# A change to a kernel

A Trainium2 kernel in raw Bass. Each change is traced through the code before it is run; then its result is given, and at the end why.

## The inputs

From the reference program:

~~~python
kernel_name = 'mk_xattn_ffn_d2_seqx_r8_2553f0'
~~~

The reference program's inputs, by name, type and shape:

~~~text
x: float32 [16, 64, 256]
ctx_512: float32 [16, 64, 64]
L0_ffn_router_w: float32 [8, 256]
L0_ffn_gate_w: float32 [8, 512, 256]
L0_ffn_up_w: float32 [8, 512, 256]
L0_ffn_down_w: float32 [8, 256, 512]
L1_xattn_Wq: float32 [2048, 256]
L1_xattn_w_kc_q: float32 [16, 128, 192]
L1_xattn_w_kc_kv: float32 [16, 128, 64]
L1_xattn_W_qr: float32 [16, 192, 64]
L1_xattn_W_kr: float32 [16, 64, 64]
L1_xattn_Wo: float32 [256, 2048]
L1_ffn_weight: float32 [256, 256]
L1_ffn_scale: float32 [256]
L1_ffn_expert_masks: float32 [32, 256, 256]
L1_ffn_router_w: float32 [32, 256]
~~~

## The kernel

This version passes the check below. Parts that the changes do not touch are left out, as marked.

~~~python
from contextlib import ExitStack
import numpy as np
import concourse.bass as bass
from concourse import mybir
F32, F32R, BF16, I32, U32 = mybir.dt.float32, mybir.dt.float32r, mybir.dt.bfloat16, mybir.dt.int32, mybir.dt.uint32
ALU, ACT, AX = mybir.AluOpType, mybir.ActivationFunctionType, mybir.AxisListType
P = 128
NT = 8
H = 256
S = 64
NPAIR = 16
NKV = 8
HD = 8
KVW = 2 * 2 * 4 * S
KV_TILE = KVW + 2 * NKV * 2 * (HD + 1)
EPS = 1e-5
MAGIC = 1.5 * 2.0 ** 23
NE = 8
FF = 512
NBLK = 24
XROW = 258
# ... lines 22 to 31 left out
NU = NH // 2
KD = 128
QD = 192
# ... lines 35 to 40 stand in the diff
C_W = C_QCOS + 3 * 2 * S
Q_SCALE = float(np.float32(1.0) / np.sqrt(np.float32(HD)))
class Chain:
    def __init__(self, eng, sem):
        self.eng, self.sem, self.base, self.n = eng, sem, 0, 0
    def __call__(self, ins):
        self.n += 1
        ins.then_inc(self.sem, 1)
# ... lines 49 to 55 left out
class Routing:
    def __init__(self, sb, s, n_e, n_blk, choices):
        n = choices * NT
        self.n_e, self.n_blk, self.choices = n_e, n_blk, choices
        self.logits = sb(f"logits{s}", [P, NT, n_e])
        self.top = sb(f"top{s}", [P, NT, 8])
        self.top_i = sb(f"top_i{s}", [P, NT, 8], U32)
# ... lines 63 to 66 left out
        self.counts = sb(f"counts{s}", [P, 3, n_e])
        self.counts_i = sb(f"counts_i{s}", [P, 2, n_e], I32)
# ... lines 69 to 75 stand in the diff
def build(nc, x, ctx_in, cst_in, sel_in, kv_in, router_w, ffn_w, fold_in, rot_in,
          weight_t, scale, masks_t, router_dt, out):
    with ExitStack() as ctx:
        places = {}
        place = [SBUF_BASE]
        def sb(name, shape, dt=F32):
            n = int(np.prod(shape[1:])) * (2 if dt == BF16 else 4)
            at = place[0]
            place[0] = (at + n + 31) // 32 * 32
            places[name] = at
            return nc.alloc_sbuf_tensor_at(name, shape, dt, offset=at)
        def over(name, base, shape, dt):
            return nc.alloc_sbuf_tensor_at(name, shape, dt, offset=places[base])
        def sem(name):
            return ctx.enter_context(nc.semaphore(name))
        bank = [ctx.enter_context(nc.psum_tensor(f"bank{i}", [P, 512], F32)) for i in range(8)]
        X = sb("X", [P, NT, H])
        ctx_sb = sb("ctx_sb", [P, 3 * NT, S])
        ctxn, ctx2 = ctx_sb[:, 0:NT], ctx_sb[:, NT:]
        cst = sb("cst", [P, C_W])
        ident = sb("ident", [P, P], BF16)
        stats = sb("stats", [P, NT, 6])
        mv = sb("mv", [P, NT, 2])
        var = sb("var", [P, NT])
        half_bits = sb("half_bits", [P, NT], I32)
        rstd = sb("rstd", [P, NT])
        root_tmp = sb("root_tmp", [P, 2, NT])
        identf = sb("identf", [P, P])
        ones = sb("ones", [P, P])
        ones_b = sb("ones_b", [P, P], BF16)
        before = sb("before", [P, P], BF16)
        before_e = sb("before_e", [NE_D, NE_D])
# ... lines 108 to 113 stand in the diff
        kvr2 = sb("kvr2", [P, 2 * NT, S])
        kvrT = sb("kvrT", [P, NT * P])
# ... lines 116 to 122 left out
        W = sb("W", [P, NE, 3, 4 * H], BF16)
        r_raw = sb("r_raw", [NE, H])
        rT = sb("rT", [P, 2, NE])
        RB = Routing(sb, "_b", NE, NBLK, 2)
        below = sb("below", [P, NBLK, NE])
        block_e = sb("block_e", [P, NBLK])
        block_ei = sb("block_ei", [P, NBLK], U32)
        below2 = sb("below2", [P, NBLK, NE])
# ... lines 131 to 136 stand in the diff
        kv = sb("kv", [P, NT, KV_TILE])
        negsel = sb("negsel", [96, 4, 512], BF16)
# ... lines 139 to 154 left out
        xg = [sb(f"xg{i}", [P, XROW], BF16) for i in range(4)]
# ... lines 156 to 161 left out
        yg = sb("yg", [P, NT, 2, H])
        assert place[0] <= SBUF_END - 2 * 4 * NT * H
        place[0] = SBUF_END - 2 * 4 * NT * H
        XN = sb("XN", [P, NT, H])
# ... lines 166 to 168 left out
        f_rot = [sb(f"f_rot{i}", [S, R_W]) for i in range(2)]
        def fold_part(i, lo, n):
            return f_all[i][:, lo:lo + 2 * n].rearrange("p (h n) -> p h n", h=2)
        f_wq, f_kcq, f_wo, f_kv = ([fold_part(i, lo, n) for i in range(2)] for lo, n in ((0, H), (2 * H, QD), (2 * H + 2 * QD, H), (4 * H + 2 * QD, S)))
        VW = sb("VW", [P, NU, H])
# ... lines 174 to 183 left out
        AW_hi = [sb(f"AW_hi{i}", [P, 2, 2 * QD], F32R) for i in range(2)]
        place[0] = places["WE"]
        AW_lo = [sb(f"AW_lo{i}", [P, 2, 2 * QD], F32R) for i in range(2)]
# ... lines 187 to 233 left out
        dgT = sb("dgT", [P, NT, 2 * P])
        pT_d += xT
# ... lines 236 to 242 stand in the diff
        sel_loaded = sem("sel_loaded")
        consts_built, bconsts_built = sem("consts_built"), sem("bconsts_built")
# ... lines 245 to 256 left out
        XN_ready, XN_turned, XNT_ready, logits_ready = sem("XN_ready"), sem("XN_turned"), sem("XNT_ready"), sem("logits_ready")
# ... lines 258 to 261 left out
        gathered = [sem(f"gathered{i}") for i in range(4)]
        xg_turned, xgT_ready, block_w_ready, gu_ready, hid_scaled = (sem(n) for n in ("xg_turned", "xgT_ready", "block_w_ready", "gu_ready", "hid_scaled"))
# ... lines 264 to 270 stand in the diff
        A_ready, A_done = (sem(n) for n in ("A_ready", "A_done"))
        V_ready, V_done, M_ready, M_done = (sem(n) for n in ("V_ready", "V_done", "M_ready", "M_done"))
        q_ready, roped_ready, keyed, qrT_ready = (sem(n) for n in ("q_ready", "roped_ready", "keyed", "qrT_ready"))
        s_ready, s_less, s_exp, prob_ready = (sem(n) for n in ("s_ready", "s_less", "s_exp", "prob_ready"))
# ... lines 275 to 290 left out
        def inverse_root(dve, link, lo=0, hi=NT):
# ... lines 292 to 298 left out
        def positions(dve, link, R, start, nth, B):
            n = R.choices * NT
            link(dve.tensor_tensor(R.base[:], R.base[:], start[:, None, :].to_broadcast([P, NT, R.n_e]), ALU.add))
            for k in range(R.choices):
                link(dve.tensor_tensor(R.picked[:], R.hot[:, k], R.base[:], ALU.mult))
                link(dve.tensor_reduce(R.pos[:, 0, k * NT:(k + 1) * NT], R.picked[:], AX.X, ALU.add))
            pos, lo, blk = (R.pos[:, i, :] for i in range(3))
            link(dve.tensor_copy(R.pos_i[:], pos))
# ... lines 307 to 313 stand in the diff
                c = slice(k * NT, (k + 1) * NT)
                dve.tensor_tensor(R.of_block[:, 1, c], R.of_block[:, 0, c],
                                  cst[:, C_TILE:C_TILE + NT, None].to_broadcast([P, NT, R.n_blk]), ALU.mult)
            dve.tensor_scalar(R.of_block[:, 2], R.of_block[:, 0], cst[:, C_ROW:C_ROW + 1], None, ALU.mult)
            dve.tensor_tensor(R.at_row[:], lo[:, :, None].to_broadcast([P, n, P]),
# ... lines 319 to 324 stand in the diff
            for back in range(NT):
                pe.matmul(B[:, back * n_e:n], (ones_b if back else before)[:], hot[:, 0:n - back * n_e],
# ... lines 327 to 331 left out
        def sort(pe, R, B, nth):
            pe.wait_ge(spots_ready, nth)
            n = R.choices * NT
            for c in range(n):
                for part in (1, 2):
# ... lines 337 to 342 stand in the diff
            link(ins)
            for t in range(NT):
                ins = dve.max_index(R.top_i[:, t, :], R.top[:, t, :], R.logits[:, t, :])
            link(ins)
        def mark(dve, link, R):
            link(dve.tensor_copy(R.top_f[:], R.top_i[:, :, 0:R.choices]))
# ... lines 349 to 352 left out
        def _(sp):
            def load_x(c):
                sp.dma_start(X[:, 2 * c:2 * c + 2, :], x.rearrange("(t p) d -> p t d", p=P)[:, 2 * c:2 * c + 2, :]).then_inc(x_loaded[c], 16)
            def load_kv(t):
                sp.dma_start(kv[:, t, :], kv_in[t]).then_inc(kv_loaded[t % 4], 16)
            def load_expert(e):
                sp.dma_start(raw[e % 3][:].rearrange("p m n -> p (m n)"), ffn_w[e]).then_inc(raw_loaded[e % 3], 16)
            load_x(0)
            load_kv(0)
            sp.dma_start(negsel[:].bitcast(F32).rearrange("p a n -> p (a n)"), sel_in).then_inc(sel_loaded, 16)
# ... lines 363 to 369 left out
            sp.dma_start(cst[:], cst_in).then_inc(cst_loaded, 16)
            sp.dma_start(ctx_sb[:].rearrange("p b d -> p (b d)"), ctx_in).then_inc(ctx_loaded, 16)
            sp.dma_start(r_raw[:], router_w).then_inc(r_loaded, 16)
            for e in range(3, NE):
                load_kv(e)
                sp.wait_ge(raw_used, e - 2)
                load_expert(e)
            def load_fold(u):
                sp.dma_start(f_all[u % 2][:], fold_in[u]).then_inc(f_loaded[u % 2], 16)
                sp.dma_start(f_rot[u % 2][:], rot_in[u]).then_inc(f_loaded[u % 2], 16)
            sp.wait_ge(raw_used, NE)
            for par in range(2):
                load_fold(par)
# ... lines 383 to 393 stand in the diff
            def load_masks(part, lo, hi):
                sp.dma_start(WE[:, lo:hi], masks_t[lo:hi].rearrange("e p n -> p e n")).then_inc(m_loaded[part], 16)
            for u in range(2, NU):
                sp.wait_ge(M_ready, u - 1)
# ... lines 398 to 400 left out
            sp.wait_ge(keyed, 2 * NU + 2)
            for n, (lo, hi) in enumerate(MASKS_LATE):
                load_masks(1 + n // 2, lo, hi)
            sp.wait_ge(sorted_stored, 16 * NT)
            sorted_rows = x_sorted.rearrange("(b p) d -> p b d", p=P)
            for g in range(4):
                sp.dma_start(dg[:, 2 * g:2 * g + 2, 0:H], sorted_rows[:, 2 * g:2 * g + 2, 0:H]).then_inc(dg_loaded[g], 16)
            for g in range(2):
                sp.dma_start(dg[:, 4 * g:4 * g + 4, H:], sorted_rows[:, 4 * g:4 * g + 4, H:]).then_inc(rest_loaded, 16)
        @block.gpsimd
        def _(pool):
# ... lines 412 to 419 left out
            pool.memset(ones_b[:], 1.0).then_inc(bconsts_built, 1)
            link(pool.memset(before[:], 0.0))
            pool.affine_select(out=before[:], in_=before[:], compare_op=ALU.is_ge, fill=1.0, base=0,
                               pattern=[[-1, P]], channel_multiplier=1).then_inc(bconsts_built, 1)
            link(pool.memset(before_e[:], 0.0))
            pool.affine_select(out=before_e[:], in_=before_e[:], compare_op=ALU.is_ge, fill=1.0, base=0,
                               pattern=[[-1, NE_D]], channel_multiplier=1).then_inc(bconsts_built, 1)
# ... lines 427 to 431 left out
            for dst, src in ((kvr2[:], ctx2), (kvr[:, :, 0, :], ctxn)):
                n = src.shape[1]
                r = rot[:, 0:n, :]
                cos = cst[:, None, C_KCOS:C_KCOS + S].to_broadcast([P, n, S])
                sin = cst[:, None, C_KSIN:C_KSIN + S].to_broadcast([P, n, S])
                link(pool.tensor_tensor(dst, src, cos, ALU.mult))
                link(pool.tensor_tensor(r[:, :, 0:32], src[:, :, 32:64], sin[:, :, 0:32], ALU.mult))
# ... lines 439 to 459 stand in the diff
                if late < 0:
# ... lines 461 to 468 left out
            for t in range(NT):
                pool.wait_ge(XN_d_ready, t + 1)
                pool.indirect_dma_start(out=x_sorted, out_offset=bass.IndirectOffsetOnAxis(ap=slot_u[:, t:t + 1], axis=0),
                                        in_=pay[:, t, :], in_offset=None).then_inc(sorted_stored, 16)
            pool.memset(acc[:], 0.0).then_inc(acc_cleared, 1)
            for b in range(NT):
                pool.wait_ge(z_final, b + 1)
                pool.indirect_dma_start(out=out, out_offset=bass.IndirectOffsetOnAxis(ap=dg[:, b, 2 * H:].bitcast(U32), axis=0),
                                        in_=dg[:, b, H:2 * H], in_offset=None).then_inc(out_stored, 16)
            pool.wait_ge(out_stored, 16 * NT)
        @block.tensor
        def _(pe):
            pe.wait_ge(consts_built, 3)
            def keys(t, kvl, bb, kvhalf):
                at = (bb * 2 + kvhalf) * 4 * S
                return kv[32 * kvl:32 * kvl + 32, t, at:at + 4 * S]
            def values(t, bb, head):
                at = KVW + (bb * NKV + head) * 2 * (HD + 1)
# ... lines 487 to 529 left out
            def weigh(t):
                if t:
                    pe.wait_ge(att_read, t)
                for r in range(2):
                    pe.wait_ge(turned_read, 4 * t + 2 * r + 2)
                    for kvhalf in range(2):
                        blk = kvhalf * 2 + r
                        for bb in range(2):
                            for j in range(4):
                                kvl, parity = 2 * r + j // 2, j % 2
                                at = (kvhalf * 2 + parity) * P + bb * S
# ... lines 541 to 554 left out
            for t in range(NT):
# ... lines 556 to 568 left out
                if t + 1 < NT:
                    turn_max(t + 1)
# ... lines 571 to 576 stand in the diff
            for k in range(2):
                mm = pe.transpose(bank[3][:, k * NE:(k + 1) * NE], r_raw[:, k * P:(k + 1) * P], identf[0:NE, 0:NE])
            mm.then_inc(r_turned, 1)
            pe.wait_ge(XN_ready, 1)
# ... lines 581 to 607 left out
            def gate_up(j, par, e):
                pe.wait_ge(xgT_ready, j + 2)
                pe.wait_ge(hid_done, j + 1)
# ... lines 611 to 621 left out
            def down(j, par, e):
                pe.wait_ge(hT_ready, j + 2)
                pe.wait_ge(y_copied, j + 1)
                for k in range(4):
# ... lines 626 to 631 stand in the diff
                    gate_up(j - 1, (j - 1) % 2, expert_of(j - 1))
            with pe.Fori(0, NBLK // 4 - 1) as i:
# ... lines 634 to 640 left out
            for j in range(NBLK - 4, NBLK):
                e_down = expert_of(j)
                turn_hidden(j, j % 2)
# ... lines 644 to 683 stand in the diff
                            mm = pe.matmul(bank[g][:], a[:, k, c * P:(c + 1) * P], b[:, k, g * 512:(g + 1) * 512],
                                           start=k == 0 and i == 0, stop=k == 1 and i == 2)
# ... lines 686 to 700 left out
                pe.wait_ge(V_done, u + 1)
# ... lines 702 to 708 left out
            def scores(u, last=False):
                pe.wait_ge(qrT_ready, 2 * u + 4)
                pe.wait_ge(A_split, 2 * u + (2 if last else 4))
                pe.sem_inc(pe_waited, 1)
# ... lines 713 to 726 left out
            def contexts(u):
                pe.wait_ge(probT_ready, 2 * u + 2)
                pe.sem_inc(pe_waited, 1)
                for n in range(2 * NT):
                    for h in range(2):
                        b = (n + NT * h) % (2 * NT)
# ... lines 733 to 750 stand in the diff
            scores(0)
            with pe.Fori(0, NU // 2 - 1) as i:
                for u, q, par in ((2 * i + 1, i + 1, 1), (2 * i + 2, i + 1, 0)):
                    rotated(u, par)
                    fold(u + 1, q, 1 - par)
# ... lines 756 to 761 left out
            pe.wait_ge(s_less, 2 * (NU - 1) + 4)
# ... lines 763 to 849 left out
        def _(act):
# ... lines 851 to 863 left out
            def over_mean(e):
                act.wait_ge(w_rec_ready, e + 1)
                act.activation(raw[e % 3][:, 0, :], raw[e % 3][:, 0, :], ACT.Identity, scale=w_rec[e % 2][:, 0:1],
                               bias=magic[:]).then_inc(w_scaled, 1)
            def magnitudes(e, m):
# ... lines 869 to 872 left out
                ins = act.activation(W[:, e, m, :], raw[e % 3][:, m, :], ACT.Abs, accum_out=w_sum[e % 2][:, m:m + 1])
                if m == 2:
                    ins.then_inc(w_summed, 1)
            def outputs(t):
# ... lines 877 to 879 left out
                act.activation(o_sb[:], bank[6][:], ACT.Copy).then_inc(pv_read, 1)
            act.wait_ge(magic_set, 1)
            act.activation(o_sb[:, 0:1], magic[:], ACT.Exp, scale=0.0).then_inc(table_loaded, 1)
# ... lines 883 to 887 left out
            for t in range(NT):
# ... lines 889 to 896 left out
                for kvl in range(1, 4):
                    if t + 1 < NT:
# ... lines 899 to 904 stand in the diff
                act.wait_ge(XN_turned, h + 1)
                act.activation(XNT[:, :, 2 * h * P:2 * (h + 1) * P], bank[4 + h % 4][:].rearrange("p (k n) -> p k n", k=2),
                               ACT.Copy).then_inc(XNT_ready, 1)
            act.wait_ge(xs_ready, 1)
            for t in range(NT):
                act.activation(xq32[:, t, :], XN[:, t, :], ACT.Identity, scale=row_max[:, 1, t:t + 1], bias=magic[:]).then_inc(xq_ready, 1)
            act.wait_ge(gap_ready, 1)
            act.activation(gate[:, 1, :], gate[:, 0, :], ACT.Exp).then_inc(gate_exp, 1)
            act.sem_inc(xgT_ready, 1)
            act.sem_inc(hT_ready, 1)
            act.sem_inc(y_copied, 1)
            def rows(j, par, r):
                act.wait_ge(xg_turned, j + 1)
                act.activation(hs[r][:, 0:1], xg[r][:, H:H + 2].bitcast(F32), ACT.Copy, scale=block_w[:, 0, bass.ds(j, 1)])
                act.activation(xgT[par][:], bank[0].bitcast(BF16)[:, 0:H], ACT.Copy).then_inc(xgT_ready, 1)
            def relus(j, par):
                act.wait_ge(gu_ready, j + 1)
                act.wait_ge(hid_done, j + 1)
                act.activation(relu[par][:], bank[1 + par][:], ACT.Relu).then_inc(relu_ready, 1)
            def hidden_scaled(j, r):
                act.wait_ge(h_scale_ready, j + 1)
                act.activation(hid[r][:], hid[r][:], ACT.Identity, scale=hs[r][:, 4:5], bias=magic[:]).then_inc(hid_scaled, 1)
            def hidden_rows(j, par):
                act.wait_ge(h_turned, j + 3)
# ... lines 929 to 935 stand in the diff
                rows(j, j % 2, j)
                if j:
# ... lines 938 to 944 stand in the diff
                    hidden_rows(j, r % 2)
                    rows(j + 4, r % 2, r)
                    relus(j + 3, (r + 1) % 2)
                    outputs(j, 2 * i + r // 2, r % 2, r)
            for j in range(NBLK - 4, NBLK):
                if j + 1 < NBLK:
                    hidden_scaled(j + 1, (j + 1) % 4)
                hidden_rows(j, j % 2)
# ... lines 953 to 969 stand in the diff
                    act.activation(prob[:, :, h, :], prob[:, :, h, :], ACT.Exp).then_inc(s_exp, 1)
            def queries(u):
                for g in range(2):
                    act.wait_ge(keyed, 2 * u + g + 3)
                    act.wait_ge(s_ready, u + 1)
                    act.activation(qrT[:, g * 512:(g + 1) * 512], bank[2 + g][:], ACT.Copy).then_inc(qrT_ready, 1)
            def probs(u):
                for g in range(2):
                    act.wait_ge(prob_turned, 2 * u + g + 1)
                    act.wait_ge(c_ready, u + 1)
                    act.activation(probT[:, g * 512:(g + 1) * 512], bank[6 + g][:], ACT.Copy).then_inc(probT_ready, 1)
            def contexts(u):
                act.wait_ge(c_ready, u + 2)
# ... lines 983 to 989 stand in the diff
                               ACT.Copy).then_inc(XNT_ready, 1)
            queries(0)
            fold(1, 1)
            exps(0)
            with act.Fori(0, NU // 2 - 1) as i:
# ... lines 995 to 1006 left out
            def copy_logits(t):
                act.wait_ge(l_ready, t + 1)
                act.activation(l_d[:, t, :], bank[6 + t % 2][:, 0:NE_D], ACT.Copy).then_inc(l_copied, 1)
# ... lines 1010 to 1017 left out
            for batch, tiles in enumerate((range(FIRST_ROWS), range(FIRST_ROWS, NT))):
# ... lines 1019 to 1023 left out
                for t in tiles:
                    act.activation(pay[:, t, 0:H], pay[:, t, H:2 * H], ACT.Identity, scale=row_scale[:, 0, t:t + 1],
                                   bias=row_scale[:, 1, t:t + 1]).then_inc(XN_d_ready, 1)
# ... lines 1027 to 1048 left out
        def _(dve):
# ... lines 1050 to 1052 left out
            def statistics(tiles):
                for t in tiles:
                    ins = dve.bn_stats(stats[:, t, :], X[:, t, :])
                link(ins)
            def aggregate():
                for t in range(NT):
                    ins = dve.bn_aggr(mv[:, t, :], stats[:, t, :])
                link(ins)
                link(dve.tensor_scalar(var[:], mv[:, :, 1], EPS, None, ALU.add))
                inverse_root(dve, link)
            def query_scale(lo, hi):
                for t in range(lo, hi):
                    ins = dve.bn_aggr(mv[:, t, :], stats[:, t, :])
# ... lines 1066 to 1106 left out
            def over_mean(e):
                dve.wait_ge(w_rec_ready, e + 1)
                for m in (1, 2):
                    ins = dve.tensor_scalar(raw[e % 3][:, m, :], raw[e % 3][:, m, :], w_rec[e % 2][:, m:m + 1], MAGIC, ALU.mult, ALU.add)
                link(ins)
            def below_one(e, m, n):
                ins = dve.tensor_scalar(W[:, e, m:m + n, :], raw[e % 3][:, m:m + n, :], MAGIC, 1.0, ALU.subtract, ALU.min)
# ... lines 1114 to 1126 left out
            for c in range(1, NT // 2):
                dve.wait_ge(x_loaded[c], 16)
                for t in (2 * c, 2 * c + 1):
                    ins = dve.bn_stats(stats[:, t, :], X[:, t, :])
# ... lines 1131 to 1154 left out
            def normalise():
                aggregate()
                for t in range(NT):
                    ins = dve.tensor_scalar(XN[:, t, :], X[:, t, :], mv[:, t, 0:1], rstd[:, t:t + 1], ALU.subtract, ALU.mult)
                ins.then_inc(XN_ready, 1)
# ... lines 1160 to 1174 left out
            dve.tensor_tensor(gate[:, 0, :], RB.top[:, :, 1], RB.top[:, :, 0], ALU.subtract).then_inc(gap_ready, 1)
            mark(dve, link, RB)
            dve.tensor_tensor(RB.hot_b[:], RB.hot[:, 0], RB.hot[:, 1], ALU.add).then_inc(hot_ready, 1)
# ... lines 1178 to 1187 left out
            link(dve.tensor_tensor_scan(upto, ones[:, 0:NE], n_blocks, 0.0, ALU.mult, ALU.add))
            link(dve.tensor_tensor(start, upto, n_blocks, ALU.subtract))
            link(dve.tensor_scalar(start, start, float(P), None, ALU.mult))
            positions(dve, link, RB, start, 1, bank[5])
            link(dve.tensor_tensor(below[:], upto[:, None, :].to_broadcast([P, NBLK, NE]),
                                   cst[:, C_IOTA:C_IOTA + NBLK, None].to_broadcast([P, NBLK, NE]), ALU.is_le))
# ... lines 1194 to 1199 stand in the diff
            link(dve.tensor_tensor(below[:], block_e[:, :, None].to_broadcast([P, NBLK, NE]),
                                   cst[:, None, C_IOTA:C_IOTA + NE].to_broadcast([P, NBLK, NE]), ALU.is_equal))
            for k in range(2):
                link(dve.tensor_tensor(below2[:], below[:], w_prod[:, k:k + 1, :].to_broadcast([P, NBLK, NE]), ALU.mult))
                link(dve.tensor_reduce(block_w[:, k, :], below2[:], AX.X, ALU.add))
            dve.sem_inc(block_w_ready, 1)
            dve.sem_inc(hid_done, 2)
            def hidden(j, r):
# ... lines 1208 to 1212 left out
                dve.tensor_tensor(hid[r][:], hid[r][:], bank[3 + par][:], ALU.mult).then_inc(hid_done, 1)
                dve.wait_ge(hid_done, j + 3)
# ... lines 1215 to 1219 left out
            def integers(j, par, r):
                dve.wait_ge(hid_scaled, j + 1)
                dve.wait_ge(h_turned, j + 1)
                dve.tensor_scalar(hid_q[par][:], hid[r][:], MAGIC, None, ALU.subtract).then_inc(hq_ready, 1)
# ... lines 1224 to 1227 left out
            with dve.Fori(1, NBLK // 4) as i:
# ... lines 1229 to 1231 left out
                    integers(4 * i + r - 1, (r - 1) % 2, (r - 1) % 4)
                link.leave(NBLK // 4 - 1, 16)
# ... lines 1234 to 1243 stand in the diff
                                  mask_m[:, None, :].to_broadcast([P, 2, 2 * P]), ALU.mult).then_inc(M_done, 1)
            def rope(u, n):
# ... lines 1246 to 1249 left out
                for r in range(2):
                    at = C_QCOS + (2 * c + r) * S
                    ins = dve.tensor_tensor(roped[n][:, r, :].rearrange("p (b s) -> p b s", s=S), src,
                                            cst[:, None, at:at + S].to_broadcast([P, 8, S]), ALU.mult)
                ins.then_inc(roped_ready, 1)
            def less_max(u, h):
                dve.wait_ge(s_ready, u + 2)
                dve.wait_ge(prob_turned, 2 * u + 0) if not isinstance(u, int) or u else None
                src = bank[4 + h][:].rearrange("p (t l) -> p t l", l=S)
                link(dve.tensor_reduce(s_stat[:, h, 0, :], src, AX.X, ALU.max))
                dve.tensor_tensor(prob[:, :, h, :], src, s_stat[:, h, 0, :, None].to_broadcast([P, NT, S]), ALU.subtract).then_inc(s_less, 1)
            def by_sum(u, h):
                dve.wait_ge(s_exp, 2 * u + h + 1)
# ... lines 1263 to 1277 stand in the diff
                                  XNT_hi[:, :, 2 * h * P:2 * (h + 1) * P].bitcast(F32), ALU.subtract).then_inc(XNT_split, 1)
            for n in range(NUNIT):
                rope(0, n)
            fold(1, 1)
            dve.wait_ge(d_loaded, 48)
            link(dve.tensor_scalar(w_raw[:], w_raw[:], 2.0, MAGIC, ALU.mult, ALU.add))
# ... lines 1284 to 1316 left out
            def scales(lo, hi):
                for t in range(lo, hi):
                    ins = dve.bn_aggr(mv[:, t, :], stats[:, t, :])
# ... lines 1320 to 1405 left out
            def pairs_d(i, last):
                packs = [blocks_of(8 // PACK * i + g) for g in range(8 // PACK)]
                for r in range(8):
# ... lines 1409 to 1412 left out
                    at = acc[:, bass.ds(b, 1), :] if r % 2 else dg[:, bass.ds(b, 1), H:2 * H]
                    at = at.rearrange("p a o -> p (a o)")
# ... lines 1415 to 1421 left out
def constants():
# ... lines 1423 to 1427 left out
    pos = np.arange(S, dtype=np.float32)
# ... lines 1429 to 1438 left out
    for ch in range(3):
        f = (ch * P + p) % QD
        for r, table in enumerate((cos, sin)):
            at = C_QCOS + (2 * ch + r) * S
# ... lines 1443 to 1447 left out
    return np.repeat(one, S, axis=1).view(np.float32)
# ... lines 1449 to 1466 left out
    return np.stack(parts, axis=2)
# ... lines 1468 to 1506 left out
~~~

## The check

Each version is built for the chip and then run in the instruction-level simulator with its race detector on. The run must end, and the outputs must be finite and agree with the reference within bounds. A version can fail by a data race, a semaphore race, a deadlock, NaN or inf, wrong values, a read of memory that it has not written, or a refusal by the build. The simulator fills memory that was never written with NaN and refuses most reads of bytes that still belong to an earlier tile.

## Change 1, to the kernel above

~~~diff
--- before.py
+++ after.py
@@ -35,6 +35,8 @@
 NUNIT = 6
 F_W = 4 * H + 2 * QD + 2 * S
 R_W = 4 * QD + P
+A_BANKS, V_BANK = (4, 5), 2
+A_BANKS_0, V_BANK_0 = (7, 0), 1
 UNITS = [(0, 0), (0, 1), (2, 0), (2, 1), (1, 0), (1, 1)]
 SBUF_BASE, SBUF_END = 16512, 229344
 C_IOTA, C_ROW, C_TILE, C_KCOS, C_KSIN, C_QCOS = 0, 128, 129, 137, 201, 265
@@ -69,7 +71,6 @@
         self.picked = sb(f"picked{s}", [P, NT, n_e])
         self.pos = sb(f"pos{s}", [P, 3, n])
         self.pos_i = sb(f"pos_i{s}", [P, n], I32)
-        self.y_index = sb(f"y_index{s}", [P, n], U32)
         self.at_row = sb(f"at_row{s}", [P, n, P], BF16)
         self.of_block = sb(f"of_block{s}", [P, 3, n, n_blk], BF16)
         self.owner = sb(f"owner{s}", [P, n_blk], U32)
@@ -108,6 +109,8 @@
         row_max = sb("row_max", [P, 4, NT])
         mask_m = sb("mask_m", [P, 2 * P])
         gate = sb("gate", [P, 2, NT])
+        slot = sb("slot", [P, NBLK], U32)
+        less_mean_q = sb("less_mean_q", [P, NT])
         kvr_place = place[0]
         kvr = sb("kvr", [P, NT, 2, S])
         rot = sb("rot", [P, 2 * NT, S])
@@ -131,6 +134,10 @@
         block_w = sb("block_w", [P, 2, NBLK])
         w_prod = sb("w_prod", [P, 2, NE])
         hs = [sb(f"hs{i}", [P, 6]) for i in range(4)]
+        slot_part = sb("slot_part", [P, 2, NT, NBLK], BF16)
+        slot_of = sb("slot_of", [P, 2, NBLK])
+        spare = sb("spare", [P, NBLK])
+        slot_f = sb("slot_f", [P, 2, NBLK])
         a_place = place[0]
         qn = [sb(f"qn{i}", [P, H]) for i in range(2)]
         rstd_q = sb("rstd_q", [P, NT])
@@ -236,7 +243,7 @@
         assert place[0] <= SBUF_END
         x_sorted = nc.dram_tensor("x_sorted", (NT * P, PAY), F32).ap()
         x_rows = nc.dram_tensor("x_rows", (NT * P, XROW // 2), U32).ap()
-        y_rows = nc.dram_tensor("y_rows", (NBLK * P, H), F32).ap()
+        y_rows = nc.dram_tensor("y_rows", ((2 * NT + NBLK) * P, H), F32).ap()
         ctx_loaded, cst_loaded, out_stored = sem("ctx_loaded"), sem("cst_loaded"), sem("out_stored")
         x_loaded = [sem(f"x_loaded{i}") for i in range(NT // 2)]
         kv_loaded = [sem(f"kv_loaded{t}") for t in range(4)]
@@ -264,7 +271,9 @@
         h_scale_ready, relu_ready = sem("h_scale_ready"), sem("relu_ready")
         hid_done, hq_ready, h_turned, hT_ready, y_ready, y_copied = (sem(n) for n in ("hid_done", "hq_ready", "h_turned", "hT_ready", "y_ready", "y_copied"))
         y_stored = [sem(f"y_stored{i}") for i in range(2)]
-        y_back, x2_ready, XNT_split = [sem(f"y_back{t}") for t in range(NT)], sem("x2_ready"), sem("XNT_split")
+        slot_parts_ready, slot_summed, slot_ready = (sem(n) for n in ("slot_parts_ready", "slot_summed", "slot_ready"))
+        y_back, x2_ready, XNT_split = [sem(f"y_back{c}") for c in range(NT // 2)], sem("x2_ready"), sem("XNT_split")
+        scales_q_ready, XN_acted = sem("scales_q_ready"), sem("XN_acted")
         kv_rotated, kv_turned, kvrT_ready = sem("kv_rotated"), sem("kv_turned"), sem("kvrT_ready")
         f_loaded = [sem(f"f_loaded{i}") for i in range(2)]
         A_split = sem("A_split")
@@ -307,7 +316,6 @@
             link(dve.tensor_scalar(R.pos_i[:], R.pos_i[:], 7, None, ALU.arith_shift_right))
             link(dve.tensor_copy(blk, R.pos_i[:]))
             link(dve.scalar_tensor_tensor(lo, blk, -float(P), pos, ALU.mult, ALU.add))
-            link(dve.tensor_copy(R.y_index[:], pos))
             link(dve.tensor_tensor(R.of_block[:, 0], blk[:, :, None].to_broadcast([P, n, R.n_blk]),
                                    cst[:, None, C_IOTA:C_IOTA + R.n_blk].to_broadcast([P, n, R.n_blk]), ALU.is_equal))
             for k in range(R.choices):
@@ -319,6 +327,11 @@
                               cst[:, None, C_IOTA:C_IOTA + P].to_broadcast([P, n, P]), ALU.is_equal).then_inc(spots_ready, 1)
             dve.wait_ge(owner_summed, nth)
             dve.tensor_copy(R.owner[:], B[:, 0:R.n_blk]).then_inc(owner_ready, 1)
+            dve.wait_ge(bconsts_built, 4)
+            for k in range(2):
+                dve.tensor_tensor(slot_part[:, k], R.of_block[:, 0, k * NT:(k + 1) * NT],
+                                  slot_of[:, k:k + 1, :].to_broadcast([P, NT, NBLK]), ALU.mult)
+            dve.sem_inc(slot_parts_ready, 1)
         def count(pe, hot_of, n_e, B, done):
             hot = hot_of[:].rearrange("p t e -> p (t e)")
             n = NT * n_e
@@ -337,6 +350,10 @@
                     mm = pe.matmul(B[:, 0:R.n_blk], R.at_row[:, c, :], R.of_block[:, part, c, :],
                                    start=c == 0 and part == 1, stop=c == n - 1 and part == 2)
             mm.then_inc(owner_summed, 1)
+            pe.wait_ge(slot_parts_ready, 1)
+            for c in range(n):
+                mm = pe.matmul(bank[7][:, 0:R.n_blk], R.at_row[:, c, :], slot_part[:, c // NT, c % NT, :], start=c == 0, stop=c == n - 1)
+            mm.then_inc(slot_summed, 1)
         def best(dve, link, R):
             for t in range(NT):
                 ins = dve.max(R.top[:, t, :], R.logits[:, t, :])
@@ -383,11 +400,11 @@
             sp.wait_ge(xrow_ready, 1)
             sp.dma_start(x_rows.rearrange("(t p) d -> p t d", p=P), xrow[:].bitcast(U32)).then_inc(xrow_stored, 16)
             for par in range(2):
-                sp.sem_inc(y_stored[par], 16)
-            with sp.Fori(0, NBLK // 2) as i:
-                for par in range(2):
-                    sp.wait_ge(y_copied, 2 * i + par + 2)
-                    sp.dma_start(y_rows[bass.ds((2 * i + par) * P, P), :], y[par][:]).then_inc(y_stored[par], 16)
+                sp.wait_ge(y_stored[par], 16 * (NBLK // 2))
+            y_by_tile = y_rows[0:2 * NT * P].rearrange("(k t p) d -> p k t d", k=2, p=P)
+            for c in range(NT // 2):
+                for k in range(2):
+                    sp.dma_start(yg[:, 2 * c:2 * c + 2, k, :], y_by_tile[:, k, 2 * c:2 * c + 2]).then_inc(y_back[c], 16)
             sp.wait_ge(x2_ready, NT)
             for dst, src in ((w_raw[:].rearrange("p k o -> p (k o)"), weight_t), (o_scale[:], scale), (rdT[:].rearrange("p k e -> p (k e)"), router_dt)):
                 sp.dma_start(dst, src).then_inc(d_loaded, 16)
@@ -439,21 +456,25 @@
                 link(pool.tensor_tensor(r[:, :, 32:64], src[:, :, 0:32], sin[:, :, 32:64], ALU.mult))
                 link(pool.tensor_tensor(dst, dst, r, ALU.add))
             pool.tensor_copy(kvr[:, :, 1, :], kvr[:, :, 0, :]).then_inc(kv_rotated, 1)
+            link(pool.tensor_scalar(spare[:], cst[:, C_IOTA:C_IOTA + NBLK], float(P), float(2 * NT * P), ALU.mult, ALU.add))
+            link(pool.tensor_scalar(slot_of[:, 0, :], spare[:], -1.0, None, ALU.mult))
+            pool.tensor_scalar(slot_of[:, 1, :], spare[:], -1.0, float(NT * P), ALU.mult, ALU.add).then_inc(bconsts_built, 1)
             pool.wait_ge(xrow_stored, 16)
             pool.wait_ge(owner_ready, 1)
-            for j in range(NBLK):
-                if j >= 4:
+            for j in range(NBLK + 8):
+                if 4 <= j < NBLK:
                     pool.wait_ge(xgT_ready, j - 2)
                     pool.wait_ge(gathered[j % 4], 16 * (j // 4))
-                pool.indirect_dma_start(out=xg[j % 4][:].bitcast(U32), out_offset=None, in_=x_rows,
-                                        in_offset=bass.IndirectOffsetOnAxis(ap=RB.owner[:, j:j + 1], axis=0)).then_inc(gathered[j % 4], 16)
-            for par in range(2):
-                pool.wait_ge(y_stored[par], 16 * (NBLK // 2) + 16)
-            for t in range(NT):
-                for k in range(2):
-                    c = k * NT + t
-                    pool.indirect_dma_start(out=yg[:, t, k, :], out_offset=None, in_=y_rows,
-                                            in_offset=bass.IndirectOffsetOnAxis(ap=RB.y_index[:, c:c + 1], axis=0)).then_inc(y_back[t], 16)
+                if j < NBLK:
+                    pool.indirect_dma_start(out=xg[j % 4][:].bitcast(U32), out_offset=None, in_=x_rows,
+                                            in_offset=bass.IndirectOffsetOnAxis(ap=RB.owner[:, j:j + 1], axis=0)).then_inc(gathered[j % 4], 16)
+                if j == 8:
+                    pool.wait_ge(slot_ready, 1)
+                if j >= 8:
+                    b = j - 8
+                    pool.wait_ge(y_copied, b + 2)
+                    pool.indirect_dma_start(out=y_rows, out_offset=bass.IndirectOffsetOnAxis(ap=slot[:, b:b + 1], axis=0),
+                                            in_=y[b % 2][:], in_offset=None).then_inc(y_stored[b % 2], 16)
             pool.wait_ge(wT_ready, 1)
             for n, (lo, hi) in enumerate(MASKS_EARLY + MASKS_LATE):
                 late = n - len(MASKS_EARLY)
@@ -571,6 +592,10 @@
                 turn_probs(t, 3)
             weigh(NT - 1)
             turn_outputs(NT - 1)
+            pe.wait_ge(kv_rotated, 1)
+            for t in range(NT):
+                mm = pe.transpose(bank[t // 4][:, (t % 4) * P:(t % 4 + 1) * P], kvr[:, t].rearrange("p a d -> p (a d)"), identf[:])
+            mm.then_inc(kv_turned, 1)
             pe.wait_ge(bconsts_built, 3)
             pe.wait_ge(x1_ready, NT)
             pe.wait_ge(r_loaded, 16)
@@ -626,6 +651,31 @@
                     mm = pe.matmul(bank[6][:, 0:H], hidT[par][:, k * P:(k + 1) * P],
                                    W[:, bass.ds(e, 1), 2, k * H:(k + 1) * H].rearrange("p a o -> p (a o)"), start=k == 0, stop=k == 3)
                 mm.then_inc(y_ready, 1)
+            def fold_queries(u, q, par, banks):
+                pe.wait_ge(f_loaded[par], 32 * q + 32)
+                for c in range(2):
+                    if banks == A_BANKS:
+                        pe.wait_ge(s_less, 2 * u + 1 + c)
+                    for h in range(2):
+                        mm = pe.matmul(bank[banks[c]][:, h * QD:(h + 1) * QD], f_wq[par][:, h, c * P:(c + 1) * P],
+                                       f_kcq[par][:, h, :], start=True, stop=True)
+                    mm.then_inc(A_ready, 1)
+            def fold_values(u, par, at):
+                for h in range(2):
+                    mm = pe.matmul(bank[at][h * S:(h + 1) * S, 0:H], f_kv[par][:, h, :], f_wo[par][:, h, :], start=True, stop=True)
+                mm.then_inc(V_ready, 1)
+            def fold_keys(u, par):
+                for r in range(2):
+                    for c, (at, n) in enumerate(((0, 64), (64, 128), (192, 64))):
+                        k0 = 64 if c == 2 else 0
+                        mm = pe.matmul(bank[3][:, r * 2 * P + at:r * 2 * P + at + n],
+                                       f_rot[par][:, r * 2 * QD + c * P:r * 2 * QD + (c + 1) * P],
+                                       f_rot[par][:, 4 * QD + k0:4 * QD + k0 + n], start=True, stop=True)
+                mm.then_inc(M_ready, 1)
+            def fold(u, q, par):
+                fold_queries(u, q, par, A_BANKS)
+                pe.wait_ge(qrT_ready, 2 * u + 2)
+                fold_values(u, par, V_BANK)
             for j in range(4):
                 turn_rows(j, 0, j)
                 if j:
@@ -644,40 +694,24 @@
                 if j + 3 < NBLK:
                     gate_up(j + 3, (j + 1) % 2, expert_of(j + 3))
                 down(j, j % 2, e_down)
+                if j == NBLK - 4:
+                    fold_queries(0, 0, 0, A_BANKS_0)
+                if j == NBLK - 3:
+                    pe.wait_ge(hid_done, NBLK + 1)
+                    fold_values(0, 0, V_BANK_0)
+                if j == NBLK - 2:
+                    fold_keys(0, 0)
             pe.sem_inc(keyed, 2)
             pe.sem_inc(s_ready, 1)
             pe.sem_inc(c_ready, 1)
-            pe.wait_ge(kv_rotated, 1)
             pe.wait_ge(y_copied, NBLK + 1)
-            for t in range(NT):
-                mm = pe.transpose(bank[4 + t // 4][:, (t % 4) * P:(t % 4 + 1) * P], kvr[:, t].rearrange("p a d -> p (a d)"), identf[:])
-            mm.then_inc(kv_turned, 1)
-            pe.wait_ge(kvrT_ready, 2)
-            def fold(u, q, par):
-                pe.wait_ge(f_loaded[par], 32 * q + 32)
-                for c in range(2):
-                    pe.wait_ge(s_less, 2 * u + 1 + c)
-                    for h in range(2):
-                        mm = pe.matmul(bank[4 + c][:, h * QD:(h + 1) * QD], f_wq[par][:, h, c * P:(c + 1) * P],
-                                       f_kcq[par][:, h, :], start=True, stop=True)
-                    mm.then_inc(A_ready, 1)
-                pe.wait_ge(qrT_ready, 2 * u + 2)
-                for h in range(2):
-                    mm = pe.matmul(bank[2][h * S:(h + 1) * S, 0:H], f_kv[par][:, h, :], f_wo[par][:, h, :], start=True, stop=True)
-                mm.then_inc(V_ready, 1)
-            def fold_keys(u, par):
-                for r in range(2):
-                    for c, (at, n) in enumerate(((0, 64), (64, 128), (192, 64))):
-                        k0 = 64 if c == 2 else 0
-                        mm = pe.matmul(bank[3][:, r * 2 * P + at:r * 2 * P + at + n],
-                                       f_rot[par][:, r * 2 * QD + c * P:r * 2 * QD + (c + 1) * P],
-                                       f_rot[par][:, 4 * QD + k0:4 * QD + k0 + n], start=True, stop=True)
-                mm.then_inc(M_ready, 1)
             def rotated(u, par):
                 pe.wait_ge(A_split, 2 * u + 2)
                 def project(n):
                     c, g = UNITS[n]
                     pe.wait_ge(roped_ready, NUNIT * u + n + 1)
+                    if isinstance(u, int) and u == 0 and n == 1:
+                        pe.wait_ge(XNT_split, NT // 2)
                     terms = ((AW_hi[par], XNT_hi), (AW_hi[par], XNT_lo), (AW_lo[par], XNT_hi))
                     for k in range(2):
                         for i, (a, b) in enumerate(terms):
@@ -733,18 +767,20 @@
                         mm = pe.matmul(bank[6 + b // NT][h * S:(h + 1) * S, (b % NT) * S:(b % NT + 1) * S], kvr2[h * S:(h + 1) * S, b, :],
                                        probT[h * S:(h + 1) * S, b * S:(b + 1) * S], start=True, stop=True)
                 mm.then_inc(c_ready, 1)
-            fold(0, 0, 0)
-            fold_keys(0, 0)
             pe.wait_ge(V_done, 1)
             pe.wait_ge(M_done, 1)
-            pe.wait_ge(XN_ready, 2)
+            pe.wait_ge(kvrT_ready, 2)
             for h in range(NT // 2):
+                if h == 0:
+                    pe.wait_ge(XN_ready, 2)
+                if h == NT // 4:
+                    pe.wait_ge(XN_acted, NT // 2)
                 for k in range(2):
                     for t in range(2):
                         mm = pe.transpose(bank[h][:, (2 * k + t) * P:(2 * k + t + 1) * P],
                                           XN[:, 2 * h + t, k * P:(k + 1) * P], identf[:])
                 mm.then_inc(XN_turned, 1)
-            pe.wait_ge(XNT_split, NT // 2)
+            pe.wait_ge(XNT_split, NT // 4)
             rotated(0, 0)
             fold(1, 0, 1)
             fold_keys(1, 1)
@@ -899,6 +935,9 @@
                         magnitudes(t + 1, kvl - 1)
                     unturn_probs(t, kvl)
             outputs(NT - 1)
+            act.wait_ge(kv_turned, 1)
+            for h in range(2):
+                act.activation(kvrT[:, h * 512:(h + 1) * 512], bank[h][:], ACT.Copy).then_inc(kvrT_ready, 1)
             act.wait_ge(r_turned, 1)
             act.activation(rT[:].rearrange("p k e -> p (k e)"), bank[3][:, 0:2 * NE], ACT.Copy).then_inc(r_ready, 1)
             for h in range(NT // 2):
@@ -929,7 +968,8 @@
                 act.activation(hidT[par][:], bank[5].bitcast(BF16)[:, 0:FF], ACT.Copy).then_inc(hT_ready, 1)
             def outputs(j, h, par, r):
                 act.wait_ge(y_ready, j + 1)
-                act.wait_ge(y_stored[par], 16 * h + 16)
+                if h:
+                    act.wait_ge(y_stored[par], 16 * h)
                 act.activation(y[par][:], bank[6][:, 0:H], ACT.Copy, scale=hs[r][:, 5:6]).then_inc(y_copied, 1)
             act.wait_ge(block_w_ready, 1)
             for j in range(4):
@@ -938,7 +978,7 @@
                     relus(j - 1, (j - 1) % 2)
                 if j == 2:
                     hidden_scaled(0, 0)
-            with act.Fori(0, NBLK // 4 - 1) as i:
+            for i in range(NBLK // 4 - 1):
                 for r in range(4):
                     j = 4 * i + r
                     hidden_scaled(j + 1, (r + 1) % 4)
@@ -953,17 +993,14 @@
                 if j + 3 < NBLK:
                     relus(j + 3, (j + 1) % 2)
                 outputs(j, j // 2, j % 2, j % 4)
-            act.wait_ge(kv_turned, 1)
-            for h in range(2):
-                act.activation(kvrT[:, h * 512:(h + 1) * 512], bank[4 + h][:], ACT.Copy).then_inc(kvrT_ready, 1)
             act.sem_inc(qrT_ready, 2)
             act.sem_inc(ctxT_ready, 2)
-            def fold(u, par):
+            def fold(u, par, banks=A_BANKS, at=V_BANK):
                 for c in range(2):
                     act.wait_ge(A_ready, 2 * u + c + 1)
-                    act.activation(AW_hi[par][:, c, :], bank[4 + c][:, 0:2 * QD], ACT.Copy).then_inc(A_done, 1)
+                    act.activation(AW_hi[par][:, c, :], bank[banks[c]][:, 0:2 * QD], ACT.Copy).then_inc(A_done, 1)
                 act.wait_ge(V_ready, u + 1)
-                act.activation(VW[:, bass.ds(u, 1), :].rearrange("p a o -> p (a o)"), bank[2][:, 0:H], ACT.Copy).then_inc(V_done, 1)
+                act.activation(VW[:, bass.ds(u, 1), :].rearrange("p a o -> p (a o)"), bank[at][:, 0:H], ACT.Copy).then_inc(V_done, 1)
             def exps(u):
                 for h in range(2):
                     act.wait_ge(s_less, 2 * u + h + 5)
@@ -983,7 +1020,10 @@
                 for g in range(2):
                     act.activation(ctxT[:, bass.ds(u, 1), g * 512:(g + 1) * 512].rearrange("p a n -> p (a n)"), bank[6 + g][:],
                                    ACT.Copy).then_inc(ctxT_ready, 1)
-            fold(0, 0)
+            fold(0, 0, A_BANKS_0, V_BANK_0)
+            act.wait_ge(scales_q_ready, 1)
+            for t in range(NT // 2, NT):
+                act.activation(XN[:, t, :], X[:, t, :], ACT.Identity, scale=rstd[:, t:t + 1], bias=less_mean_q[:, t:t + 1]).then_inc(XN_acted, 1)
             for h in range(NT // 2):
                 act.wait_ge(XN_turned, NT // 2 + h + 1)
                 act.activation(XNT_hi[:, :, 2 * h * P:2 * (h + 1) * P], bank[h][:].rearrange("p (k n) -> p k n", k=2),
@@ -1194,6 +1234,11 @@
             link(dve.tensor_reduce(block_e[:], below[:], AX.X, ALU.add))
             link(dve.tensor_scalar(block_e[:], block_e[:], float(NE - 1), None, ALU.min))
             dve.tensor_copy(block_ei[:], block_e[:]).then_inc(block_e_ready, 1)
+            dve.wait_ge(slot_summed, 1)
+            dve.tensor_scalar(slot_f[:, 0, :], bank[7][:, 0:NBLK], 0.0, cst[:, C_ROW:C_ROW + 1], ALU.is_ge, ALU.mult)
+            link(dve.tensor_tensor(slot_f[:, 1, :], spare[:], bank[7][:, 0:NBLK], ALU.add))
+            link(dve.tensor_tensor(slot_f[:, 1, :], slot_f[:, 1, :], slot_f[:, 0, :], ALU.add))
+            dve.tensor_tensor(slot[:], slot_f[:, 1, :], bank[5][:, 0:NBLK], ALU.add).then_inc(slot_ready, 1)
             link(dve.tensor_tensor(w_prod[:, 0, :], w_mean[:, :, 0], w_mean[:, :, 0], ALU.mult))
             link(dve.tensor_tensor(w_prod[:, 0, :], w_prod[:, 0, :], w_mean[:, :, 1], ALU.mult))
             link(dve.tensor_scalar(w_prod[:, 1, :], w_mean[:, :, 2], 1.0 / QMAX, None, ALU.mult))
@@ -1234,10 +1279,10 @@
             integers(NBLK - 1, (NBLK - 1) % 2, (NBLK - 1) % 4)
             dve.sem_inc(roped_ready, 2)
             dve.sem_inc(s_less, 4)
-            def fold(u, par):
+            def fold(u, par, banks=A_BANKS):
                 for c in range(2):
                     dve.wait_ge(A_done, 2 * u + c + 1)
-                    dve.tensor_tensor(AW_lo[par][:, c, :], bank[4 + c][:, 0:2 * QD], AW_hi[par][:, c, :].bitcast(F32),
+                    dve.tensor_tensor(AW_lo[par][:, c, :], bank[banks[c]][:, 0:2 * QD], AW_hi[par][:, c, :].bitcast(F32),
                                       ALU.subtract).then_inc(A_split, 1)
                 dve.wait_ge(M_ready, u + 1)
                 dve.tensor_tensor(MW[par][:], bank[3][:].rearrange("p (r n) -> p r n", r=2),
@@ -1263,15 +1308,19 @@
                 link(dve.tensor_reduce(s_stat[:, h, 1, :], prob[:, :, h, :], AX.X, ALU.add))
                 link(dve.reciprocal(s_stat[:, h, 2, :], s_stat[:, h, 1, :]))
                 dve.tensor_tensor(prob[:, :, h, :], prob[:, :, h, :], s_stat[:, h, 2, :, None].to_broadcast([P, NT, S]), ALU.mult).then_inc(prob_ready, 1)
-            fold(0, 0)
+            fold(0, 0, A_BANKS_0)
             for t in range(NT):
-                dve.wait_ge(y_back[t], 32)
+                dve.wait_ge(y_back[t // 2], 32)
                 link(dve.scalar_tensor_tensor(X[:, t, :], yg[:, t, 0, :], gate[:, 0, t:t + 1], X[:, t, :], ALU.mult, ALU.add))
                 dve.scalar_tensor_tensor(X[:, t, :], yg[:, t, 1, :], gate[:, 1, t:t + 1], X[:, t, :],
                                          ALU.mult, ALU.add).then_inc(x2_ready, 1)
                 dve.wait_ge(x2_ready, t + 1)
                 link(dve.bn_stats(stats[:, t, :], X[:, t, :]))
-            normalise()
+            aggregate()
+            dve.scalar_tensor_tensor(less_mean_q[:], mv[:, :, 0], -1.0, rstd[:], ALU.mult, ALU.mult).then_inc(scales_q_ready, 1)
+            for t in range(NT // 2):
+                ins = dve.tensor_scalar(XN[:, t, :], X[:, t, :], mv[:, t, 0:1], rstd[:, t:t + 1], ALU.subtract, ALU.mult)
+            ins.then_inc(XN_ready, 1)
             for h in range(NT // 2):
                 dve.wait_ge(XNT_ready, NT // 2 + h + 1)
                 dve.tensor_tensor(XNT_lo[:, :, 2 * h * P:2 * (h + 1) * P], bank[h][:].rearrange("p (k n) -> p k n", k=2),
~~~

### Trace

1. The hunks in order.
- Constants `A_BANKS, V_BANK = (4, 5), 2` and `A_BANKS_0, V_BANK_0 = (7, 0), 1`.
- `y_index` goes. `slot`, `less_mean_q`, `slot_part`, `slot_of`, `spare` and `slot_f` come. `y_rows` grows to (2·8+24)·128 = 5120 rows.
- Semaphores `slot_parts_ready`, `slot_summed`, `slot_ready`, `scales_q_ready` and `XN_acted` come; `y_back` goes from 8 to 4.
- `positions` (Vector) builds `slot_part`; `sort` (Tensor) sums it into bank 7.
- SP drops its y stores and loads `yg` linearly. Pool scatters y by `slot`.
- Tensor: kv turning moves to banks 0 and 1 before the logits; the first fold moves into the last block trips. Waits on `XNT_split` and `XN_acted` are split.
- Scalar: `kvrT` is copied earlier, the block loop is unrolled, and half of XN is made there.
- Vector: `slot` is computed, `fold(0, 0)` takes its banks as an argument, and half of XN is made there.

2. Slot arithmetic. `spare[b]` = 128b + 2048, `slot_of[0]` = -spare, `slot_of[1]` = 1024 - spare. The largest magnitude is 2048 + 23·128 = 4992 = 39·128, exact in bf16. An owned place gives bank 7 = -spare + 1024k, always negative (b=0, k=1: -1024), so `is_ge` yields 0 and slot = 1024k + owner. An unowned place gives 0, so slot = spare + row, at most 4992+127 = 5119. That is in range, and destinations are unique within a scatter. Values and bounds are right.

3. Who orders the inputs of `slot_part`? `slot_of` comes from Pool. `bconsts_built` gains 1 each for `ones_b`, `before` and `before_e`, and the fourth with `slot_of[:, 1, :]`. The others are linked, so `dve.wait_ge(bconsts_built, 4)` covers them. `of_block[:, 0]` is linked.

4. Who orders the output of `slot_part`? Vector runs two `dve.tensor_tensor(slot_part[:, k], ...)` with neither `link` nor `.then_inc`. Next comes `dve.sem_inc(slot_parts_ready, 1)`. Tensor does `pe.wait_ge(slot_parts_ready, 1)` and then reads `slot_part[:, c // NT, c % NT, :]` in 16 matmuls. Is a standalone increment a completion signal? The Trainium skill's PSUM page states that a semaphore operation is executed by the sequencer, which waits only for earlier instructions to be dispatched; an increment on a trailing sequencer instruction may fire while the producer runs. For completion the increment belongs on the producing instruction, on a later compute instruction of the same engine or on a drain, unless a wait for the producer's completion or an explicit drain stands before it.

5. Could another edge close it? Tensor has already passed `spots_ready`, which precedes these writes. `owner_summed` goes from Tensor to Vector. `owner_ready` is raised by the copy before them. `slot_ready` and `block_w_ready` come later. No printed line between the writes and `sort`'s matmuls waits for them. Elsewhere, `dve.sem_inc(block_w_ready, 1)` stands behind a `link(...)` on the last reduce, the form this place lacks. Other standalone increments (`s_less` by 4, `roped_ready` by 2, `keyed` by 2) are credits with no data behind them. The timing is tight: Vector starts after `owner_summed`, so Tensor has nothing to do by then but wait on `slot_parts_ready`. The read of `slot_part` is unordered with its write.

6. Vector's `slot` block. `slot_f[:, 0, :]` is unlinked, but the next instruction is linked and Vector is FIFO, so the third reads a finished value. Each add has at most one PSUM input. Bank 7 is covered by `slot_summed`; bank 5 by `owner_summed`, passed in `positions`. The operands are legal.

7. Does Pool's merged loop hang? At j=8 it waits `xgT_ready` 6, i.e. rows(4), then `slot_ready`. rows(4) needs only gathers 0..4. Scatter 0 wants `y_copied` 2: the credit 1 plus outputs(0). In a middle trip, scatter 10 follows gather 18, which needs `xgT_ready` 16, rows(14); Scalar does that in trip 10 before outputs(10). outputs(12) waits `y_stored[0]` 16·6, scatters 0..10 even, and scatter 10 needs nothing beyond trip 10. At the end j=31, b=23 wants `y_copied` 25, which outputs(23) supplies. SP waits 16·12 on each parity, matching 12 scatters. No cycle.

8. `y_back[c]` gets two loads of 16, and Vector waits 32 on `y_back[t // 2]`. The count matches.

9. Early fold. After j=20, banks 7 and 0: bank 0's last row turn is block 23, and gate_up(23) waited `xgT_ready` 25, rows(23). Bank 7's earlier reader, the slot computation, precedes `block_w_ready`. After j=21, bank 1 follows `hid_done` 25 = credit 2 + hidden(0..22), whose relu read bank 1. Bank 3 after j=22 is covered by the same wait. Bank 2 and bank 4 belong to block 23 and are left alone. These are ordered.

10. XN halves. Transposes use banks 0..3; `V_done` 1 frees bank 1, and `M_done` 1, after both A splits on Vector, frees 0 and 3. `scales_q_ready` follows the linked aggregate, so Scalar reads finished `rstd`. `XN_acted` reaches 4 = NT//2. Unit (0, 0) uses columns 0..511, i.e. h=0,1, hence `XNT_split` 2; n=1 waits 4.

11. kv turning in banks 0 and 1: the earlier users of those banks in the attention part are in omitted lines. Later writers follow Scalar's `XNT_ready`, issued after the `kvrT` copies on the same FIFO engine.

12. Weighing. Step 4 is the only fault found, it lies on every schedule, and it is met during the sort, before any block runs. It should be reported as unordered write and read of `slot_part`. The doubt left is whether the builder's `sem_inc` adds a drain, which no printed line shows. The forecast is a data race.

Verdict before the run: it fails with a data race (chance of passing: 22 in 100).

### Result

The version read memory that it had not written, or went out of bounds.

~~~text
RuntimeError: Attempt to read data for sbuf tensor slot_part_110 (id: 67) accessed memory that's uninitialized
~~~

## Trying a fix

Step 4 found it: `slot_part_110` in the message is `slot_part`, read by `sort`'s matmuls behind `dve.sem_inc(slot_parts_ready, 1)` while still unwritten. The increment must sit on the second product, after which both in-order Vector writes are finished.

~~~diff
--- before.py
+++ after.py
@@ -330,7 +330,7 @@
             dve.wait_ge(bconsts_built, 4)
             for k in range(2):
-                dve.tensor_tensor(slot_part[:, k], R.of_block[:, 0, k * NT:(k + 1) * NT],
-                                  slot_of[:, k:k + 1, :].to_broadcast([P, NT, NBLK]), ALU.mult)
-            dve.sem_inc(slot_parts_ready, 1)
+                ins = dve.tensor_tensor(slot_part[:, k], R.of_block[:, 0, k * NT:(k + 1) * NT],
+                                        slot_of[:, k:k + 1, :].to_broadcast([P, NT, NBLK]), ALU.mult)
+            ins.then_inc(slot_parts_ready, 1)
         def count(pe, hot_of, n_e, B, done):
             hot = hot_of[:].rearrange("p t e -> p (t e)")
~~~

The increment now fires when the product for k = 1 completes, and Vector finishes its instructions in order, as the unlinked `of_block` writes before `spots_ready` already rely on. The semaphore still reaches 1, so no count or space total changes. The remaining risk is a second fault further on, in the scatter, the early fold or the split of `XN`, where some buffer places and bank users rest on left-out lines. Chance of passing: 80 in 100.

The patched version passed the check.

The pass confirms that, in the simulator, nothing else stops the version once the increment sits on the second product; the patched version was not run on a chip. The patch cures the fault: `slot_parts_ready` now signals that the products are complete. It gives up no overlap and no part of the change. The other printed `sem_inc` with data behind it, `dve.sem_inc(block_w_ready, 1)`, follows a `link(...)`. It needs no mending if `link` waits for the instruction's increment, which rests on the left-out lines of `Chain`.

## Why change 1 failed

The deciding rule is on the Trainium skill's PSUM page: completion is signalled by an increment attached to the producing instruction or to a drain, not by a later operation of the sequencer with neither a wait for the producer nor a drain before it. Before the change `sort` read only operands covered by `spots_ready`, whose increment sits on the last Vector write, that of `R.at_row`.

By that same page a chip could go wrong too: the matmuls could sum stale bytes into bank 7, from which `slot` is made, and the scatter into `y_rows` could then use wrong rows (not run).

The trace in hindsight. Steps 4 and 5 reach the cause. Step 12 goes wrong: "The forecast is a data race." It assumed, without asking what the bytes held before the write, that an unordered write and read shows first as a race. The printed code answers that: `slot_part = sb("slot_part", [P, 2, NT, NBLK], BF16)` is new, the loop in `positions` is its only printed writer, and the only printed call of `positions` is the one with `RB`. No printed line leaves an older value to read, so a read that comes too early is a read of unwritten memory, which the check refuses by name.

Step 12 also kept a doubt whether `sem_inc` adds a drain. The result fits no such drain, and the skill page already treats a drain as a separate instruction.

The other counts hold on recount: rows up to 5119, `xgT_ready` 6 at j = 8, 12 scatters for each parity, `hid_done` 25. The trace named no second fault, and the patched version showed none in the check.

To carry over. When a new buffer is handed from one engine to another, check that the increment sits on the last producing instruction, on a later compute instruction of the same engine or on a drain behind it. A trailing `sem_inc` is enough only where a wait for the producer's completion or an explicit drain of its engine stands before it. If nothing wrote an SBUF buffer before and the read runs while it is still unwritten, as here, expect the early read to be reported as uninitialised memory rather than as a race.
